# A change to a kernel

A Trainium2 kernel in raw Bass. Each change is traced through the code before it is run; then its result is given, and at the end why.

## The inputs

From the reference program:

~~~python
kernel_name = 'mk_metaformer_d4_conv_nhwc256_r4_3f35fd'
~~~

The reference program's inputs, by name, type and shape:

~~~text
x: float32 [4, 32, 32, 64]
L0_conv_W_in: float32 [256, 64]
L0_conv_conv_w: float32 [128, 1, 4]
L0_conv_conv_b: float32 [128]
L0_conv_W_out: float32 [64, 128]
L0_ffn_Wg: float32 [64, 8]
L0_ffn_bg: float32 [8]
L0_ffn_W1: float32 [8, 64, 256]
L0_ffn_b1: float32 [8, 256]
L0_ffn_W2: float32 [8, 256, 64]
L0_ffn_b2: float32 [8, 64]
L1_conv_rhs: float32 [3, 3, 64, 64]
L1_ffn_Wr: float32 [64, 8]
L1_ffn_br: float32 [8]
L1_ffn_W1: float32 [8, 64, 128]
L1_ffn_b1: float32 [8, 128]
L1_ffn_W2: float32 [8, 128, 64]
L1_ffn_b2: float32 [8, 64]
L1_ffn_gamma: float32 [64]
L1_ffn_beta: float32 [64]
L2_conv_w1: float32 [64, 4]
L2_conv_b1: float32 [4]
L2_conv_w2: float32 [4, 64]
L2_conv_b2: float32 [64]
L2_ffn_W_gat: float32 [64, 16]
L2_ffn_att_src: float32 [4, 4]
L2_ffn_att_dst: float32 [4, 4]
L2_ffn_b_gat: float32 [16]
L2_ffn_ln_gamma: float32 [16]
L2_ffn_ln_beta: float32 [16]
L2_ffn_W1: float32 [4, 64, 128]
L2_ffn_b1: float32 [4, 128]
L2_ffn_W2: float32 [4, 128, 64]
L2_ffn_b2: float32 [4, 64]
L2_ffn_edge_index: int32 [2, 262144]
L3_conv_h: float32 [8]
L3_ffn_router_w: float32 [8, 64]
L3_ffn_w1: float32 [8, 682, 64]
L3_ffn_w2: float32 [8, 64, 682]
L3_ffn_w3: float32 [8, 682, 64]
~~~

## The kernel

This version passes the check below. Parts that the changes do not touch are left out, as marked.

~~~python
from contextlib import ExitStack
import concourse.bass as bass
from concourse import mybir
F32 = mybir.dt.float32
BF16 = mybir.dt.bfloat16
F16 = mybir.dt.float16
I32 = mybir.dt.int32
U32 = mybir.dt.uint32
ALU = mybir.AluOpType
ACT = mybir.ActivationFunctionType
AX = mybir.AxisListType
RMAX = bass.bass_isa.ReduceOp.max
P = 128
B, H, W, C = 4, 32, 32, 64
NT = W
GT = 4
NG = NT // GT
L = H * W
GN = GT * P
DI = 2 * C
TAPS = 4
XW = (NT + TAPS - 1) * P
L0F = (8, 128, 2)
L1F = (8, 128, 1)
L2F = (4, 128, 1)
L3F = (8, 114, 6)
MOES = [L0F, L1F, L2F, L3F]
CHUNK0 = [NG * sum(e * f for e, _, f in MOES[:m]) for m in range(5)]
UNIT0 = [NG * sum(e for e, _, _ in MOES[:m]) for m in range(5)]
HEADS, HK = 4, 4
N_EDGES = 262144
NODES = B * H * W
EPP = N_EDGES // P
TOP = 8
SEG = 256
NSEG = EPP // SEG
NEAR_ROUNDS = 5
NEAR_LIST = NSEG * NEAR_ROUNDS * TOP
BLK = TOP
NBLK = EPP // BLK
SHORT_BLOCKS = 24
SURE_BLOCKS = 20
SHORT_ROUNDS = SHORT_BLOCKS // NG
FQ = 64
FARB = 16
FAR_STEPS = EPP // FARB
FAR_PER_BLOCK = 2 * (FAR_STEPS // (2 * SURE_BLOCKS))
FAR_FIRST = FAR_STEPS - SURE_BLOCKS * FAR_PER_BLOCK
EDGE_STEPS = 14
SRCW = 2 * HEADS + HEADS * HK
DSTW = 2 * HEADS
MSG = HEADS * HK + HEADS
PAD = W + 2
CAPACITY = -(-NODES * 5 // (4 * 8))
QMAX = 127.0
ROUND = 1.5 * 2.0 ** 23
FT = 8
X_SCALE, W_SCALE = 32.0, 64.0
UNSCALE = 1.0 / (X_SCALE * W_SCALE)
UP3H = 8 * 684
UP3 = 2 * UP3H + 36
DN3 = 8 * 6 * C
UP_PIECES, DN_PIECES = 6, 2
PIECE, DN_PIECE = UP3 // UP_PIECES, DN3 // DN_PIECES
PIECES = UP_PIECES + DN_PIECES
LAG = 3
KEEP_AT, TURN_AT = 9, 10
H_SCALE = 1.0 / 8
DN_UNSCALE = 1.0 / (H_SCALE * W_SCALE)
class Steps:
    def __init__(self, eng, sem):
        self.eng, self.sem, self.at, self.i, self.per, self.first = eng, sem, 0, None, 0, 0
    def __call__(self, ins):
        ins.then_inc(self.sem, 1)
        self.at += 1
        self.eng.wait_ge(self.sem, self.at if self.i is None else self.i * self.per + self.at)
    def enter(self, i, per):
        self.i, self.per, self.first = i, per, self.at
    def leave(self, times):
        assert self.at - self.first == self.per, (self.at - self.first, self.per)
        self.at = self.first + times * self.per
        self.i = None
def settle(eng, sem):
    eng.sem_inc(sem, 1)
def run_blocks(eng, total, block, beside=None):
    with eng.Fori(0, SURE_BLOCKS // 2) as pair:
        for half in range(2):
            block(pair * 2 + half, pair, half)
            if beside:
                beside(pair * 2 + half)
    for b in range(SURE_BLOCKS, SHORT_BLOCKS):
        with eng.If(total > b):
            block(b, b // 2, b % 2)
    with eng.If(total > SHORT_BLOCKS):
        with eng.Fori(SHORT_BLOCKS // 2, NBLK // 2) as pair:
            for half in range(2):
                block(pair * 2 + half, pair, half)
def build_program(nc, a, out, upto=99):
    ctx = ExitStack()
    def sb(name, shape, dt=F32):
        return ctx.enter_context(nc.sbuf_tensor(name, shape, dt))
    def sem(name):
        return ctx.enter_context(nc.semaphore(name))
    with ctx:
        X = sb("X", [P, NT, C])
        XC = sb("XC", [P, NT, C])
        Y = sb("Y", [P, NT, C])
        SQ = sb("SQ", [P, NT, C])
        ACC = sb("ACC", [P, NT, C])
        yT = sb("yT", [P, NT * P], F16)
        yg = sb("yg", [P, 2, GT, 2, C], F16)
        ygf = sb("ygf", [P, 2, GT, C])
        hS = sb("hS", [P, 12, GN])
        arena = sb("arena", [P, 12288])
        keys = sb("keys", [P, EPP + 2 * BLK])
        sil = sb("sil", [P, 3, GN])
        comb = sb("comb", [P, 2, GT, C])
        ident = sb("ident", [P, P])
        identb = sb("identb", [P, P], BF16)
        identh = sb("identh", [P, P], F16)
        ones = sb("ones", [P, P])
        blk32 = sb("blk32", [P, B])
        iotaP = sb("iotaP", [P, P])
        iotaW = sb("iotaW", [P, W])
        lnsum = sb("lnsum", [P, NT])
        lnneg = sb("lnneg", [P, NT])
        lnvar = sb("lnvar", [P, NT])
        lnsd = sb("lnsd", [P, NT])
        rstd = sb("rstd", [P, NT])
        logit = sb("logit", [P, NT, 16])
        gate = sb("gate", [P, NT, 8])
        gex = sb("gex", [P, NT, 8])
        gsum = sb("gsum", [P, 4, NT])
        gst = sb("gst", [P, GT * 8])
        gTs = sb("gTs", [GT * 8, P])
        small = sb("small", [P, 256])
        w0in = sb("w0in", [P, 2, 2 * DI], F16)
        w0out = sb("w0out", [DI, C])
        c0w = sb("c0w", [DI, TAPS])
        c0b = sb("c0b", [DI, 1])
        gw1 = sb("gw1", [C, 8])
        gwp = {m: sb(f"gwp{m}", [P, 2, n], F16) for m, n in ((0, 8), (2, 16), (3, 8))}
        gb = [sb(f"gb{m}", [P, 16]) for m in range(4)]
        up = [sb(f"up{m}", [P, 2, e * f * k], F16) for m, (e, k, f) in enumerate(MOES[:3])]
        ub = [sb(f"ub{m}", [P, e * f]) for m, (e, k, f) in enumerate(MOES[:3])]
        dn = [sb(f"dn{m}", [k, e * f, C]) for m, (e, k, f) in enumerate(MOES[:3])]
        dn3 = sb("dn3", [P, DN3 // C, 2 * C], F16)
        db = [sb(f"db{m}", [GT * 8, GT, C]) for m in range(3)]
        rhsq = sb("rhsq", [P, 6, C], BF16)
        seg = sb("seg", [P, SEG])
        best = sb("best", [P, NEAR_ROUNDS * TOP])
        srow = sb("srow", [P, C])
        gam1 = sb("gam1", [P, C])
        bet1 = sb("bet1", [P, C])
        se1 = sb("se1", [C, 4])
        se1b = sb("se1b", [4, 1])
        se2 = sb("se2", [4, C])
        se2b = sb("se2b", [P, C])
        att = sb("att", [P, 2, 16])
        gatv = sb("gatv", [P, 3, 16])
        hb = sb("hb", [P, 2, FT])
        rc = sb("rc", [P, C])
        rcp = sb("rcp", [P, 2, C], F16)
        rh = sb("rh", [P, P])
        twoid = sb("twoid", [P, C])
        lastsel = sb("lastsel", [P, P])
        halfsel = sb("halfsel", [FQ, 2, P])
        zerob = sb("zerob", [P, P], BF16)
        iotaQ = sb("iotaQ", [P, FQ, FARB], BF16)
        farhi = sb("farhi", [P, EPP], BF16)
        farlo = sb("farlo", [P, EPP], BF16)
        segcnt = sb("segcnt", [P, NSEG])
        counts = sb("counts", [P, 2, 2])
        plan = sb("plan", [P, 4], I32)
        fardst = sb("fardst", [P, NT])
        esrc = arena[:, 0:EPP].bitcast(I32)
        edst = arena[:, EPP:2 * EPP].bitcast(I32)
        isnear, nodebits = Y[:].rearrange("p t c -> p (t c)"), SQ[:].rearrange("p t c -> p (t c)").bitcast(I32)
        farhot = Y[:].rearrange("p t c -> p (t c)").bitcast(BF16).rearrange("p (s k q c) -> p s k q c", s=2, k=2, q=FQ)
        farcnt = Y[0:FQ].rearrange("p t c -> p (t c)")[:, 0:FQ]
        xbuf = arena[:, 0:XW]
        zs = arena[:, XW:XW + NT * P]
        spread = arena[:, 0:2 * BLK * W * MSG].rearrange("p (s c w m) -> p s c w m", s=2, c=BLK, w=W)
        onehot = arena[:, 10240:10240 + 2 * BLK * P].rearrange("p (s c q) -> p s c q", s=2, c=BLK)
        up3 = arena[:, 0:UP3].bitcast(F16).rearrange("p (k n) -> p k n", k=2)
        nearlist = sil[:].rearrange("p a n -> p (a n)")[:, 512:512 + NEAR_LIST]
        shortlist = sil[:].rearrange("p a n -> p (a n)")[:, 832:832 + SHORT_BLOCKS * BLK]
        outs = farlo[:].bitcast(F32).rearrange("p (s n) -> p s n", s=2)
        hid = farhi[:].bitcast(F32).rearrange("p (s n) -> p s n", s=2)
        hidp = hS[:].rearrange("p a n -> p (a n)").bitcast(F16).rearrange("p (a k n) -> p a k n", a=12, k=2)
        stage_up, at = [], XW + NT * P
        for e, k, f in MOES[:3]:
            stage_up.append(arena[:, at:at + e * k * f])
            at += e * k * f
        assert at <= 12288
        sil_flat = sil[:].rearrange("p a n -> p (a n)")
        stage_w0 = sil_flat[:, 0:2 * DI]
        stage_gw = {m: sil_flat[:, o:o + n] for m, o, n in ((0, 256, 8), (2, 264, 16), (3, 280, 8))}
        cu = hS[:, 0:2, :]
        csu = hS[:, 2:4, :]
        cy = hS[:, 4:6, :]
        qg = hS[:, 0:1, :].rearrange("p a n -> p (a n)").bitcast(BF16).rearrange("p (s t d c) -> p s t d c", s=2, t=GT, d=2)
        qf = hS[:, 1, :].rearrange("p (s t c) -> p s t c", s=2, t=GT)
        wqf = hS[0:C, 2:4, :].rearrange("p a n -> p (a n)")[:, 0:576]
        wqb = hS[0:C, 9:12, :].rearrange("p a n -> p (a n)")[:, 600:600 + 288].bitcast(BF16)
        qpad = hS[:, 2:11, :].rearrange("p a n -> p (a n)").bitcast(BF16)[:, 0:2 * PAD * P].rearrange(
            "p (k x n) -> p k x n", k=2, x=PAD)
        rq = hS[0:C, 9:12, :].rearrange("p a n -> p (a n)")
        maskH = hS[:, 0:2, :].rearrange("p a n -> p (a n)").rearrange("p (t q) -> p t q", t=FT)
        maskC = hS[:, 2:3, :].rearrange("p a n -> p (a n)").rearrange("p (t q) -> p t q", t=FT)
        piece = hS[:, 3:12, :].rearrange("p a n -> p (a n)")[:, 0:2 * PIECE].rearrange("p (s n) -> p s n", s=2)
        hn = hS[:, 0, :].rearrange("p (t k) -> p t k", t=NT)
        stab = hS[:, 1:3, :].rearrange("p a n -> p (a n)")[:, 0:NT * SRCW].rearrange("p (t k) -> p t k", t=NT)
        dtab = hS[:, 3, 0:NT * DSTW].rearrange("p (t k) -> p t k", t=NT)
        gsrc = hS[:, 4, 0:2 * BLK * SRCW].rearrange("p (s c k) -> p s c k", s=2, c=BLK)
        gdst = hS[:, 5, 0:2 * BLK * DSTW].rearrange("p (s c k) -> p s c k", s=2, c=BLK)
        em = hS[:, 6, 0:2 * BLK * MSG].rearrange("p (s c k) -> p s c k", s=2, c=BLK)
        ei = hS[:, 7, 0:2 * 3 * BLK].bitcast(I32).rearrange("p (s k c) -> p s k c", s=2, k=3)
        epart = hS[:, 7, 128:128 + 3 * BLK].bitcast(I32).rearrange("p (k c) -> p k c", k=3)
        ef = hS[:, 8, 0:3 * BLK].rearrange("p (k c) -> p k c", k=3)
        ew = hS[:, 8, 64:64 + BLK * HEADS].rearrange("p (c k) -> p c k", c=BLK)
        av = hS[:, 11, 0:4 * NT * HEADS].rearrange("p (k t h) -> p k t h", k=4, t=NT)
        aggr = hS[:, 9:11, :].rearrange("p a n -> p (a n)")[:, 0:NT * MSG].rearrange("p (t k) -> p t k", t=NT)
        ps = [ctx.enter_context(nc.psum_tensor(f"ps{n}", [P, 512], F32)) for n in range(8)]
        src_rows = nc.dram_tensor("src_rows", [NODES, SRCW], F32, kind="Internal").ap()
        dst_rows = nc.dram_tensor("dst_rows", [NODES, DSTW], F32, kind="Internal").ap()
        x_in = sem("x_in")
        edges_in = sem("edges_in")
        w0_in = sem("w0_in")
        w_in = sem("w_in")
        masks_in = sem("masks_in")
        piece_in = [sem(f"piece_in{h}") for h in range(2)]
        piece_cut = sem("piece_cut")
        weights_cut = sem("weights_cut")
        edges_left = sem("edges_left")
        tables_out = sem("tables_out")
        stored = sem("stored")
        pool_const = sem("pool_const")
        carried = sem("carried")
        dve_step = sem("dve_step")
        act_step = sem("act_step")
        pool_step = sem("pool_step")
        ask_act, act_done = sem("ask_act"), sem("act_done")
        ask_pe, pe_done = sem("ask_pe"), sem("pe_done")
        ask_pool, pool_done = sem("ask_pool"), sem("pool_done")
        group_made = sem("group_made")
        group_turned = sem("group_turned")
        turned_copied = sem("turned_copied")
        turned_used = sem("turned_used")
        product_read = sem("product_read")
        xz_copied = sem("xz_copied")
        conv_made = sem("conv_made")
        conv_silu = sem("conv_silu")
        conv_gated = sem("conv_gated")
        conv_out = sem("conv_out")
        conv_added = sem("conv_added")
        hid_full = sem("hid_full")
        hid_act = sem("hid_act")
        hid_made = sem("hid_made")
        high_done = sem("high_done")
        low_done = [sem(f"low_done{h}") for h in range(2)]
        out_kept = sem("out_kept")
        out_turned = sem("out_turned")
        sil_done = sem("sil_done")
        down_done = sem("down_done")
        comb_done = sem("comb_done")
        gate_staged = sem("gate_staged")
# ... lines 268 to 293 left out
        W_LOADS = 46
        POOL_CONSTS = 17
        PE_EDGES = 14
# ... lines 297 to 310 left out
            def load(dst, src):
                n_w[0] += 16
                sp.dma_start(dst, src).then_inc(w_in, 16)
            def rows(v):
                return v.partition_broadcast(P)
            def load_twice(dst, src):
                load(dst[0:C], src)
                load(dst[C:P], src)
# ... lines 319 to 372 left out
        def _(v):
# ... lines 374 to 376 left out
            def ask(who, ins):
                ins.then_inc(asks[who][0], 1)
                asked[who] += 1
            def answer(who):
                v.wait_ge(asks[who][1], asked[who])
            def bc(ap, shape):
                return ap.to_broadcast(shape)
# ... lines 384 to 391 left out
            def layer_norm(src, eps):
                st(v.tensor_reduce(lnsum[:], src[:], AX.X, ALU.add))
                st(v.tensor_scalar(lnneg[:], lnsum[:], -1.0 / C, None, ALU.mult))
                ask("act", v.tensor_tensor(XC[:], src[:], bc(lnneg[:].unsqueeze(2), [P, NT, C]), ALU.add))
                answer("act")
                st(v.tensor_reduce(lnvar[:], SQ[:], AX.X, ALU.add))
                ask("act", v.tensor_scalar(lnvar[:], lnvar[:], 1.0 / C, eps, ALU.mult, ALU.add))
                answer("act")
                st(v.reciprocal(rstd[:], lnsd[:]))
            def normalised(dst):
                st(v.tensor_tensor(dst[:], XC[:], bc(rstd[:].unsqueeze(2), [P, NT, C]), ALU.mult))
# ... lines 403 to 416 left out
            def group_norm(g, half):
                st(v.scalar_tensor_tensor(ygf[:, half], XC[:, bass.ds(g * GT, GT), :], X_SCALE,
                                          bc(rstd[:, bass.ds(g * GT, GT)].unsqueeze(2), [P, GT, C]), ALU.mult, ALU.mult))
                cut_group(half)
            def cut_group(half):
                st(v.tensor_copy(yg[:, half, :, 0], ygf[:, half]))
                v.tensor_tensor(yg[:, half, :, 1], ygf[:, half], yg[:, half, :, 0], ALU.subtract).then_inc(group_made, 1)
            def read_logits(width, bias, dst):
                def read(g, half, n):
                    o = ps[2 + half][:, 0:GT * width].rearrange("p (t k) -> p t k", t=GT)
                    d = dst[:, bass.ds(g * GT, GT), 0:width]
                    if bias is None:
                        v.tensor_scalar(d, o, UNSCALE, None, ALU.mult).then_inc(product_read, 1)
                    else:
                        v.scalar_tensor_tensor(d, o, UNSCALE, bc(bias.unsqueeze(1), [P, GT, width]), ALU.mult, ALU.add).then_inc(product_read, 1)
                return read, 0
# ... lines 433 to 452 left out
            def softmax_row():
                lg, mx, sm, rec = logit[:, 0, 0:8], gsum[:, 0, 0:1], gsum[:, 1, 0:1], gsum[:, 2, 0:1]
                st(v.tensor_reduce(mx, lg, AX.X, ALU.max))
                ask("act", v.tensor_scalar(gex[:, 0, 0:8], lg, mx, None, ALU.subtract))
                answer("act")
                st(v.tensor_reduce(sm, gex[:, 0, 0:8], AX.X, ALU.add))
                st(v.reciprocal(rec, sm))
                st(v.tensor_scalar(lg, gex[:, 0, 0:8], rec, None, ALU.mult))
            def image_means():
                ask("pe", v.tensor_reduce(SQ[:, 0, :], Y[:].rearrange("p t c -> p c t"), AX.X, ALU.add))
                answer("pe")
            def round_clip(dst, src, scale, tmp):
                st(v.tensor_scalar(tmp, src, scale, ROUND, ALU.mult, ALU.add))
                st(v.tensor_scalar(tmp, tmp, ROUND, QMAX, ALU.subtract, ALU.min))
                return v.tensor_scalar(dst, tmp if len(dst.shape) == len(tmp.shape) else
                                       bc(tmp.unsqueeze(2), list(dst.shape)), -QMAX, None, ALU.max)
            def sort_round(source, r):
                b = best[:, r * TOP:(r + 1) * TOP]
                settle(v, carried)
                st(v.max(b, source))
                settle(v, carried)
                st(v.match_replace(source, b, source, 0.0))
            def sort_segment(g, e):
                if e == 0:
                    st(v.tensor_copy(seg[:], keys[:, bass.ds(g * SEG, SEG)]))
                if e < NEAR_ROUNDS:
                    sort_round(seg[:], e)
                if e == NEAR_ROUNDS:
                    st(v.tensor_copy(nearlist[:, bass.ds(g * (NEAR_ROUNDS * TOP), NEAR_ROUNDS * TOP)], best[:]))
            def sort_list(g, e):
                if e < SHORT_ROUNDS:
                    sort_round(nearlist, e)
                if e == SHORT_ROUNDS:
                    st(v.tensor_copy(shortlist[:, bass.ds(g * (SHORT_ROUNDS * TOP), SHORT_ROUNDS * TOP)],
                                     best[:, 0:SHORT_ROUNDS * TOP]))
            def experts(m, T, beside=None, beside_steps=0):
                E, KH, FC = MOES[m]
# ... lines 490 to 501 left out
                    def combine(e):
                        u = g * E + (e + UNIT0[m])
                        v.wait_ge(down_done, u + 3)
                        v.tensor_tensor(comb[:, e % 2], ps[4 + e % 2][:, 0:GT * C].rearrange("p (t c) -> p t c", t=GT),
                                        bc(gst[:].rearrange("p (t e) -> p t e", t=GT)[:, :, e:e + 1], [P, GT, C]),
                                        ALU.mult).then_inc(comb_done, 1)
                        v.wait_ge(comb_done, u + 3)
                        st(v.tensor_tensor(tg, tg, comb[:, e % 2], ALU.add))
# ... lines 510 to 514 left out
            def experts3():
                E, KH, FC = L3F
# ... lines 517 to 521 left out
                    def whole(k):
                        n = g * (E * FC) + k
                        v.wait_ge(sil_done, n + 3)
                        v.wait_ge(low_done[k % 2], g * (E * FC // 2) + (k // 2 + 1))
                        v.scalar_tensor_tensor(hid[:, k % 2], ps[3 + k % 3][:, :], UNSCALE * H_SCALE,
                                               sil[:, k % 3, :], ALU.mult, ALU.mult).then_inc(hid_made, 1)
                    def low(k):
                        slot = hidp[:, k % (2 * FC)]
                        v.wait_ge(high_done, g * (E * FC) + (k + 3))
                        v.tensor_tensor(slot[:, 1], hid[:, k % 2], slot[:, 0], ALU.subtract).then_inc(low_done[0], 1)
                    def combine(e):
                        v.wait_ge(out_turned, g * E + (e + 3))
                        v.tensor_tensor(comb[:, e % 2], ps[7][:, 0:GT * C].rearrange("p (t c) -> p t c", t=GT),
                                        bc(gst[:].rearrange("p (t e) -> p t e", t=GT)[:, :, e:e + 1], [P, GT, C]),
                                        ALU.mult).then_inc(comb_done, 1)
                        v.wait_ge(comb_done, g * E + (e + UNIT0[3] + 3))
                        st(v.tensor_tensor(xg, xg, comb[:, e % 2], ALU.add))
# ... lines 539 to 574 left out
            def read_nothing(g, half, n):
                pass
# ... lines 577 to 751 left out
                def cut_keys(b, half, es):
                    kb = keys[:, bass.ds(b * BLK, BLK)]
                    es(v.tensor_scalar(ei[:, half, 0], kb, -1.0, 0.0, ALU.add, ALU.max))
                    es(v.tensor_scalar(ei[:, half, 1], ei[:, half, 0], NODES - 1, None, ALU.bitwise_and))
                    v.tensor_scalar(ei[:, half, 2], ei[:, half, 0], 12, None, ALU.logical_shift_right).then_inc(idx_ready, 1)
                def count_far(i, n):
                    v.wait_ge(far_counted, i + (n + 1))
                    for k, part in enumerate((farhi, farlo)):
                        v.tensor_tensor(farhot[:, n % 2, k], iotaQ[:],
                                        bc(part[:, bass.ds(i * FARB + n * FARB, FARB)].unsqueeze(1), [P, FQ, FARB]),
                                        ALU.is_equal).then_inc(far_made, 1)
# ... lines 763 to 800 left out
                def count_beside(b):
                    for n in range(FAR_PER_BLOCK):
                        count_far(b * FAR_PER_BLOCK, FAR_FIRST + n)
# ... lines 804 to 885 left out
                def copy_group(g, half):
                    st(v.tensor_scalar(ygf[:, half], ACC[:, bass.ds(g * GT, GT), :], X_SCALE, None, ALU.mult))
                    cut_group(half)
                def add_group(g, half, n):
                    xg = X[:, bass.ds(g * GT, GT), :]
                    v.scalar_tensor_tensor(xg, ps[2 + half][:, 0:GT * C].rearrange("p (t c) -> p t c", t=GT), UNSCALE, xg,
                                           ALU.mult, ALU.add).then_inc(product_read, 1)
# ... lines 893 to 902 left out
        def _(s):
            done = [0]
            def asked():
                done[0] += 1
                s.wait_ge(ask_act, done[0])
            def layer_norm():
                asked()
                s.activation(SQ[:], XC[:], ACT.Square).then_inc(act_done, 1)
                asked()
                s.activation(lnsd[:], lnvar[:], ACT.Sqrt).then_inc(act_done, 1)
            def exp_gates(n_tiles, E):
                asked()
                s.activation(gex[:, 0:n_tiles, 0:E], gex[:, 0:n_tiles, 0:E], ACT.Exp).then_inc(act_done, 1)
            def turn_groups(stage, after=None):
                with s.Fori(0, NG // 2) as it:
                    for half in range(2):
                        n = it * 2 + half + NG * stage
                        s.wait_ge(group_turned, n + 3)
                        s.activation(yT[:, bass.ds((it * 2 + half) * GN, GN)], ps[half][:, 0:GN // 2].bitcast(F16),
                                     ACT.Copy).then_inc(turned_copied, 1)
                        if after:
                            after(it * 2 + half, half)
            def experts(m):
                E, KH, FC = MOES[m]
# ... lines 927 to 940 left out
            def experts3():
                E, KH, FC = L3F
                with s.Fori(0, NG) as g:
                    def high(k):
                        e = k // FC
                        s.wait_ge(hid_made, g * (E * FC) + (k + 4))
                        if k % FC == 0:
                            s.wait_ge(down_done, g * E + (e + UNIT0[3] + 1))
                        s.activation(hidp[:, k % (2 * FC), 0], hid[:, k % 2], ACT.Copy).then_inc(high_done, 1)
                    def keep(e):
                        s.wait_ge(down_done, g * E + (e + UNIT0[3] + 3))
                        s.wait_ge(out_turned, g * E + (e + 1))
                        s.activation(outs[:, e % 2], ps[6][:, :], ACT.Copy).then_inc(out_kept, 1)
                    for k in range(E * FC):
# ... lines 955 to 958 left out
                        if k:
                            high(k - 1)
                        if k >= KEEP_AT and (k - KEEP_AT) % FC == 0:
                            keep((k - KEEP_AT) // FC)
                    high(E * FC - 1)
                    keep(E - 1)
            layer_norm()
            s.wait_ge(w0_in, 80)
            def copy_xz(g, half):
                s.wait_ge(turned_used, g + 3)
                s.activation(xbuf[:, bass.ds(g * GN + (TAPS - 1) * P, GN)], ps[4 + half][:, :], ACT.Copy, scale=UNSCALE).then_inc(xz_copied, 1)
                s.activation(zs[:, bass.ds(g * GN, GN)], ps[6 + half][:, :], ACT.Silu, scale=UNSCALE).then_inc(xz_copied, 1)
# ... lines 971 to 1030 left out
        def _(t):
# ... lines 1032 to 1044 left out
            def logits(w, width, base):
                def product(g, half, n):
                    t.wait_ge(product_read, g + (base + 1))
                    settle(t, carried)
                    for j in range(GT):
                        for k in range(2):
                            ins = t.matmul(ps[2 + half][:, j * width:(j + 1) * width], yT[:, bass.ds(g * GN + j * P, P)],
                                           w[:, k], start=(k == 0), stop=(k == 1))
                    ins.then_inc(turned_used, 1)
                return product
            def experts3():
                E, KH, FC = L3F
# ... lines 1057 to 1059 left out
                with t.Fori(0, NG) as g:
                    x = yT[:, bass.ds(g * GN, GN)]
                    def project_up(k):
                        t.wait_ge(hid_made, g * (E * FC) + (k + 1))
                        settle(t, carried)
                        for q in range(2):
                            for part in range(2):
                                at = q * UP3H + k * KH
                                ins = t.matmul(ps[3 * q + k % 3][:, :], up3[:, part, at:at + P], x,
                                               start=(part == 0), stop=(part == 1))
                        ins.then_inc(hid_full, 1)
                    def project_down(k):
                        e, f = k // FC, k % FC
                        t.wait_ge(low_done[k % 2], g * (E * FC // 2) + (k // 2 + 2))
                        if f == 0:
                            t.wait_ge(out_kept, g * E + (e + 2))
                        for part in range(2):
                            ins = t.matmul(ps[6][:, :], dn3[:, k], hidp[:, k % (2 * FC), part],
                                           start=(f == 0 and part == 0), stop=(f == FC - 1 and part == 1))
                        if f == FC - 1:
                            ins.then_inc(down_done, 1)
                    def turn(e):
                        t.wait_ge(out_kept, g * E + (e + 3))
                        t.wait_ge(comb_done, g * E + (e + UNIT0[3] + 2))
                        for j in range(GT):
                            ins = t.matmul(ps[7][:, j * C:(j + 1) * C], outs[:, e % 2, j * P:(j + 1) * P], twoid[:],
                                           start=True, stop=True)
                        ins.then_inc(out_turned, 1)
                    for k in range(E * FC):
                        project_up(k)
                        if k >= LAG:
                            project_down(k - LAG)
                        if k >= TURN_AT and (k - TURN_AT) % FC == 0:
                            turn((k - TURN_AT) // FC)
                    for k in range(E * FC - LAG, E * FC):
                        project_down(k)
                    turn(E - 1)
            def experts(m, stage, reads, ups):
                E, KH, FC = MOES[m]
# ... lines 1099 to 1102 left out
                    def project_up(e):
                        for f in range(FC):
                            k = e * FC + f
                            n = g * (E * FC) + (k + CHUNK0[m])
                            t.wait_ge(hid_act, n + 1)
                            settle(t, carried)
                            for q, w in enumerate(ups):
                                for part in range(2):
                                    ins = t.matmul(ps[2 * q + k % 2][0:KH, :], w[:, part, k * KH:(k + 1) * KH], x,
                                                   start=(part == 0), stop=(part == 1))
                            ins.then_inc(hid_full, 1)
                    def project_down(e):
                        u = g * E + (e + UNIT0[m])
                        t.wait_ge(hid_act, g * (E * FC) + ((e + 1) * FC + CHUNK0[m] + 2))
                        t.wait_ge(comb_done, u + 1)
                        for j in range(GT):
                            for f in range(FC):
                                ins = t.matmul(ps[4 + e % 2][:, j * C:(j + 1) * C],
                                               hS[0:KH, (e % 2) * FC + f, j * P:(j + 1) * P],
                                               dn[m][:, e * FC + f, :], start=(f == 0), stop=(f == FC - 1))
                        ins.then_inc(down_done, 1)
                    def turn_gates():
                        t.wait_ge(gate_staged, g + NG * m + 1)
                        t.wait_ge(gate_copied, g + NG * m + 1)
                        t.transpose(ps[6][0:GT * 8, 0:P], gst[:], ident[:]).then_inc(gate_turned, 1)
                    def bias():
                        t.wait_ge(gate_copied, g + NG * m + 2)
                        t.wait_ge(bias_read, g + NG * m + 1)
                        t.matmul(ps[7][:, 0:GT * C], gTs[:], db[m][:].rearrange("p t c -> p (t c)"), start=True,
                                 stop=True).then_inc(bias_done, 1)
# ... lines 1133 to 1142 left out
            def ask():
                asked[0] += 1
                t.wait_ge(ask_pe, asked[0])
# ... lines 1146 to 1148 left out
            def project_xz(g, half, n):
                t.wait_ge(xz_copied, g * 2 + 2)
                for bank in range(2):
                    for part in range(2):
                        ins = t.matmul(ps[4 + 2 * bank + half][:, :], w0in[:, part, bank * DI:(bank + 1) * DI],
                                       yT[:, bass.ds(g * GN, GN)], start=(part == 0), stop=(part == 1))
                ins.then_inc(turned_used, 1)
# ... lines 1156 to 1170 left out
            def no_product(g, half, n):
                t.sem_inc(turned_used, 1)
# ... lines 1173 to 1234 left out
                def add_block(b, pair, half):
                    for c in range(BLK):
                        t.wait_ge(spread_made, b * (2 * BLK) + 2 * (c + 1))
                        for k in range(2):
                            ins = t.matmul(ps[6 + k][:, 0:16 * MSG], onehot[:, half, c],
                                           spread[:, half, c, k * 16:(k + 1) * 16, :].rearrange("p w m -> p (w m)"),
                                           start=False, stop=False, skip_group_check=True)
                    ins.then_inc(block_added, 1)
                def count_far(i, n):
                    t.wait_ge(far_made, i * 2 + 2 * (n + 1))
                    settle(t, carried)
                    for c in range(FARB):
                        ins = t.matmul(ps[5][0:FQ, 0:FQ], farhot[:, n % 2, 0, :, c], farhot[:, n % 2, 1, :, c],
                                       start=False, stop=False, skip_group_check=True)
                    ins.then_inc(far_counted, 1)
                def count_beside(b):
                    for n in range(FAR_PER_BLOCK):
                        count_far(b * FAR_PER_BLOCK, FAR_FIRST + n)
# ... lines 1253 to 1277 left out
        def _(q):
# ... lines 1279 to 1282 left out
            def const(ins):
                ins.then_inc(pool_const, 1)
                cst[0] += 1
                q.wait_ge(pool_const, cst[0])
# ... lines 1287 to 1310 left out
            def cut(parts, whole):
                for ins in (lambda: q.tensor_scalar(whole, whole, W_SCALE, None, ALU.mult),
                            lambda: q.tensor_copy(parts[:, 0], whole),
                            lambda: q.tensor_tensor(parts[:, 1], whole, parts[:, 0], ALU.subtract)):
                    ins().then_inc(pool_step, 1)
                    cuts[0] += 1
                    q.wait_ge(pool_step, cuts[0])
# ... lines 1318 to 1333 left out
                def gather_block(b, pair, half):
                    q.wait_ge(idx_ready, b + 1)
                    q.wait_ge(rows_used, b + 1)
                    settle(q, carried)
                    for c in range(BLK):
                        q.indirect_dma_start(gsrc[:, half, c], None, src_rows,
                                             bass.IndirectOffsetOnAxis(ap=ei[:, half, 1, c:c + 1].bitcast(U32), axis=0)).then_inc(src_in[half], 16)
                        q.indirect_dma_start(gdst[:, half, c], None, dst_rows,
                                             bass.IndirectOffsetOnAxis(ap=ei[:, half, 2, c:c + 1].bitcast(U32), axis=0)).then_inc(dst_in[half], 16)
# ... lines 1343 to 1355 left out
            if upto >= 10:
                E, KH, FC = L3F
# ... lines 1358 to 1362 left out
_UPTO = 99
def kernel(**inputs):
# ... lines 1365 to 1369 left out
    def give(name, v):
        v = np.ascontiguousarray(v)
        arrays[f"in_{name}"] = v
        aps[name] = nc.dram_tensor(f"in_{name}", v.shape, mybir.dt.from_np(v.dtype), kind="ExternalInput").ap()
# ... lines 1374 to 1381 left out
    def ups(w, k, f):
        e, c, h = w.shape
        r = np.zeros((c, e, k * f), w.dtype)
        r[:, :, 0:h] = w.transpose(1, 0, 2)
        return r.reshape(c, e * k * f)
    def downs(w, k, f):
        e, h, c = w.shape
        r = np.zeros((e, k * f, c), w.dtype)
        r[:, 0:h, :] = w
        return r.reshape(e * f, k, c).transpose(1, 0, 2)
# ... lines 1392 to 1436 left out
    out = nc.dram_tensor("out_x", (P, NT, C), F32, kind="ExternalOutput").ap()
# ... lines 1438 to 1441 left out
~~~

## The check

Each version is built for the chip and then run in the instruction-level simulator with its race detector on. The run must end, and the outputs must be finite and agree with the reference within bounds. A version can fail by a data race, a semaphore race, a deadlock, NaN or inf, wrong values, a read of memory that it has not written, or a refusal by the build. The simulator fills memory that was never written with NaN and refuses most reads of bytes that still belong to an earlier tile.

## Change 1, to the kernel above

~~~diff
--- before.py
+++ after.py
@@ -64,7 +64,7 @@
 PIECE, DN_PIECE = UP3 // UP_PIECES, DN3 // DN_PIECES
 PIECES = UP_PIECES + DN_PIECES
 LAG = 3
-KEEP_AT, TURN_AT = 9, 10
+KEEP_AT, TURN_AT = 9, 11
 H_SCALE = 1.0 / 8
 DN_UNSCALE = 1.0 / (H_SCALE * W_SCALE)
 class Steps:
~~~

### Trace

1. The diff has one hunk: `KEEP_AT, TURN_AT = 9, 10` becomes `9, 11`. In the printed code `TURN_AT` steers `turn(e)` in the PE loop of `experts3`. That touches PSUM bank ps[7], the `outs` slots, and the semaphores `out_kept`, `comb_done` and `out_turned`. `KEEP_AT` is unchanged.

2. Is every expert still turned once? E=8 and FC=6 give k=0..47. The old places were k=10,16,...,46 for e=0..6. The new ones are k=11,17,...,47, and (47-11)/6=6, so e=0..6 again. The tail `turn(E - 1)` gives e=7. That makes eight `out_turned` increments per trip, in the same order. The new last place is the last k of the range, with none to spare.

3. Bases, as implied by the waits: `combine(e)` waits `out_turned` at g*8+e+3, so the base is 2. `turn(e)` waits `out_kept` at e+3, so keep(e) is done with base 2. `comb_done` at e+UNIT0[3]+2 means combine(e-1) is done. The printed `low` increments only `low_done[0]`, while `project_down` waits on `low_done[k % 2]`. The odd ones must come from left-out code, perhaps the Pool part of `experts3`; the change leaves that split alone.

4. Can ps[6] be overwritten before it is kept? The last down matmul of e is `project_down(6e+5)`, at PE k=6e+8. At k=6e+9, `project_down(6e+6)` has f=0 and waits `out_kept` at e+2 for the next expert's index, e'=e+1. That is e+3, so keep(e) is done. The turn does not guard this bank, so its move opens nothing there.

5. Can `outs[:, e % 2]` be overwritten while the later turn reads it? `keep(e)` waits `out_turned` at g*8+e+1, which is turn(e-2) finished. For e=2 in trip 0 the value is 3, reached by turn(0), now at PE k=11. keep(2) sits at ACT k=21. The wait holds it however late the turn is. Across trips, keep(0) of g=1 waits 9, which is turn(6) of g=0 (2+7); keep(1) waits 10, turn(7).

6. ps[7] is written by turn(e) and read by DVE `combine(e)`. The write waits for combine(e-1), and the read waits for turn(e). Each wait stands in front of its own instruction, so the bank has one user at a time.

7. Did PE instructions now ahead of the turn lean on its waits? They are `project_up(6e+11)` and `project_down(6e+8)`. The first waits `hid_made` at k+1. Since whole(k) brings it to k+4, that is whole(k-3), and whole itself waited `sil_done`. Banks k%3 and 3+k%3 are therefore both read. The second has f=2 and waits `low_done[0]` for its own low half; that low waited `high_done`, so both halves of the `hidp` slot are written. Neither needs the turn.

8. Does turning inside a later accumulation harm ps[6]? At k=11 the group of e=1 has f=0..2 done. The turn matmuls go to ps[7], a different bank, and `start=True` clears bits only in its own bank, as the Trainium skill's PSUM page states. The group in ps[6] survives.

9. Can the later turn form a cycle? turn(0) now also follows up(11), which needs whole(8), and down(8), which needs low(8). low(8) needs high(8), issued at ACT k=9 before keep(0). keep(0) needs down(5), at PE k=8. For e=3 the numbers are up(29), whole(26) and low(26). For e=6 they are up(47), whole(44) and low(44), with keep(6) at ACT k=45. None of these waits on turn(e) in printed code. keep(2), the first ACT user of turn(0), is at k=21.

10. DVE issues combine(e) in order with whole and low, and its place is left out. It must come after low(6e+8). If it is tied to `TURN_AT` with an offset of zero, it lands at k=11..47 and stays complete. An offset could push combine(6) past k=47. The printed lines show no such offset, so that stays unresolved and is not counted as a fault.

11. Weighing: no printed access loses its order, counts match, and the accumulation banks are separate. The riskiest access is the later read of `outs` by turn(e) against keep(e+2), closed by `s.wait_ge(out_turned, g * E + (e + 1))`. The forecast is a pass, with a remaining chance of deadlock from the unseen DVE placement of combine.

Verdict before the run: it passes the check (chance of passing: 77 in 100).

### Result

The version passed the check.

## Why change 1 passed

A near version deadlocked:

~~~text
DeadlockException: Deadlock detected!
simulate(): machine quiescent with 23 timeline(s) still parked — deadlock:
  Core 0: DVE waits for PE, PE waits for DVE.
  The program has branches, so an instruction said to be still to come may never run.
  Core 0: DVE is stuck at I-3261 (TensorTensor, kernel.py:534): out_turned (Sem141) is 8 and must be >= 9. PE I-6612 (Matmult, kernel.py:1085) adds 1 on each pass of its loop, and PE is stuck in that loop at I-7117; 6 more instructions would add to it.
[cut]
~~~

From that version to this one:

~~~diff
--- before.py
+++ after.py
@@ -64,6 +64,6 @@
 PIECE, DN_PIECE = UP3 // UP_PIECES, DN3 // DN_PIECES
 PIECES = UP_PIECES + DN_PIECES
-LAG = 5
-KEEP_AT, TURN_AT = 11, 12
+LAG = 3
+KEEP_AT, TURN_AT = 9, 11
 H_SCALE = 1.0 / 8
 DN_UNSCALE = 1.0 / (H_SCALE * W_SCALE)
~~~

The move is most exposed at the end of the PE loop. `if k >= TURN_AT and (k - TURN_AT) % FC == 0:` must pick seven values of k below 48, because the tail issues only `turn(E - 1)`, which is turn(7). With `TURN_AT` at 11 the places are 11, 17, ..., 47, so turn(6) sits on the very last k. With the base of 2, the eight turns bring `out_turned` to 10 in trip 0.

The near version has `TURN_AT` at 12. Its places are 12, ..., 42, giving e=0..5, and e=6 would need k=48. Turns 0 to 5 leave `out_turned` at 2+6=8. combine(6) waits for 6+3=9, exactly the printed "is 8 and must be >= 9".

PE is likely held in the tail `turn(7)`, whose `comb_done` wait needs combine(6); the message names I-7117 without its wait. The deciding rule comes from the code: every expert index needs its turn in either the loop or the tail. `LAG = 5` is not needed to explain the stall.

On a chip. No chip run of this version is shown, and a pass in the simulator leaves that open.

The trace in hindsight. The forecast was right. Step 2 decided it: it counted k=11..47 for e=0..6 plus the tail, and noted "none to spare", which is the edge the near version falls over. Recounted, steps 4 and 5 hold (`out_kept` e+3; `out_turned` 3, 9 and 10), and so do step 7 (f=2, whole(k-3)) and step 9 (k=29 and 47, ACT k=21 and 45). Step 3 guessed at the Pool part for the odd `low_done`, and step 10 rested on the left-out DVE placement of combine. The pass settles in the simulator that this placement neither drops combine(6) nor deadlocks.

To carry over. When a software-pipeline offset such as `TURN_AT` changes, list the loop indices it selects up to the last one, and check that these plus the tail calls cover every unit once.
